# A change to a kernel

A Trainium2 kernel in Tile. Each change is traced through the code before it is run; then its result is given, and at the end why.

## The inputs

From the reference program:

~~~python
kernel_name = 'mk_conv_attn_hybrid_d4_conv_nhwc256_0fd46f'
~~~

The reference program's inputs, by name, type and shape:

~~~text
x: float32 [4, 32, 32, 256]
L0_conv_ln1_g: float32 [256]
L0_conv_ln1_b: float32 [256]
L0_conv_w_in: float32 [256, 512]
L0_conv_b_in: float32 [512]
L0_conv_conv_w: float32 [3, 3, 1, 512]
L0_conv_conv_b: float32 [512]
L0_conv_w_x: float32 [512, 144]
L0_conv_w_dt: float32 [16, 512]
L0_conv_dt_bias: float32 [512]
L0_conv_A_log: float32 [512, 64]
L0_conv_D_skip: float32 [512]
L0_conv_ln2_g: float32 [512]
L0_conv_ln2_b: float32 [512]
L0_conv_w_out: float32 [512, 256]
L0_conv_b_out: float32 [256]
L1_conv_w1: float32 [1, 1, 256, 128]
L1_conv_b1: float32 [128]
L1_conv_g1: float32 [128]
L1_conv_be1: float32 [128]
L1_conv_m1: float32 [128]
L1_conv_v1: float32 [128]
L1_conv_w2: float32 [3, 3, 4, 128]
L1_conv_b2: float32 [128]
L1_conv_g2: float32 [128]
L1_conv_be2: float32 [128]
L1_conv_m2: float32 [128]
L1_conv_v2: float32 [128]
L1_conv_w3: float32 [1, 1, 128, 256]
L1_conv_b3: float32 [256]
L2_attn_edge_index: int32 [2, 69632]
L2_attn_Wq: float32 [256, 256]
L2_attn_bq: float32 [256]
L2_attn_Wk: float32 [256, 256]
L2_attn_bk: float32 [256]
L2_attn_Wv: float32 [256, 256]
L2_attn_bv: float32 [256]
L2_attn_Wo: float32 [256, 256]
L2_attn_bo: float32 [256]
L2_attn_gamma: float32 [256]
L2_attn_beta: float32 [256]
L2_ffn_router_w: float32 [8, 256]
L2_ffn_w1: float32 [8, 256, 256]
L2_ffn_b1: float32 [8, 256]
L2_ffn_w2: float32 [8, 256, 256]
L2_ffn_b2: float32 [8, 256]
L3_attn_W_in: float32 [256, 1024]
L3_attn_b_in: float32 [1024]
L3_attn_W_conv: float32 [512, 512]
L3_attn_b_conv: float32 [512]
L3_attn_A_log: float32 [512, 16]
L3_attn_W_bc: float32 [512, 32]
L3_attn_b_bc: float32 [32]
L3_attn_W_dt: float32 [512, 512]
L3_attn_b_dt: float32 [512]
L3_attn_W_out: float32 [512, 256]
L3_attn_b_out: float32 [256]
L3_ffn_gate_w: float32 [256, 8]
L3_ffn_gate_b: float32 [8]
L3_ffn_W1: float32 [8, 256, 512]
L3_ffn_b1: float32 [8, 512]
L3_ffn_W2: float32 [8, 512, 256]
L3_ffn_b2: float32 [8, 256]
~~~

## The kernel

This version passes the check below. Parts that the changes do not touch are left out, as marked.

~~~python
# ... lines 1 to 4 stand in the diff
from concourse.masks import make_block_diagonal, make_identity
F32 = mybir.dt.float32
BF16 = mybir.dt.bfloat16
I32 = mybir.dt.int32
AF = mybir.ActivationFunctionType
ALU = mybir.AluOpType
AX = mybir.AxisListType
PSUM = bass.MemoryType.PSUM
DRAM = bass.MemoryType.DRAM
P = 128
NB = 4
L = 1024
TB = L // P
C = 256
DI = 512
DC = DI // P
HEADS, HD = 8, 32
NEXP = 8
NEG = -1.0e30
SCATTERS = ((0, 64), (64, 96), (96, 160), (160, 288), (288, 544))
SCANS = ((0, 0), (0, 1), (3, 0), (0, 2), (3, 1), (0, 3), (3, 2), (3, 3))
# ... lines 26 to 33 stand in the diff
LATEST = 5
LEAD, LAG, TICKS = 0.0, 4.0, 2
VEC_PACKS = (
    (
        ("L0_conv_ln1_g", 2), ("L0_conv_ln1_b", 2), ("L0_conv_b_in", 4), ("L0_conv_conv_w", 36),
        ("L0_conv_conv_b", 4), ("L0_conv_dt_bias", 4), ("L0_conv_D_skip", 4), ("L0_conv_ln2_g", 4),
        ("L0_conv_ln2_b", 4), ("L1_conv_b1", 1), ("L1_conv_g1", 1), ("L1_conv_be1", 1),
# ... lines 41 to 51 left out
def matmul_us(out, lhsT=None, rhs=None, **_):
    if lhsT is None:
# ... lines 54 to 60 left out
def by_columns(per, fixed, of=0):
    def us(*args, **kw):
        x = args[of] if len(args) > of else next(iter(kw.values()))
        return fixed + per * 1e-3 * columns(x)
    return us
class Metered:
    COST = {
        "tensor": {"matmul": matmul_us, "transpose": lambda out, *_: 0.3},
        "vector": {
# ... lines 70 to 72 left out
            "reciprocal": by_columns(6.5, 0.1), "bn_stats": by_columns(1.3, 0.06, 1),
            "bn_aggr": lambda *_: 0.18,
        },
        "scalar": {"activation": by_columns(0.95, 0.18), "copy": by_columns(0.95, 0.18)},
        "gpsimd": {
            "tensor_tensor": by_columns(2.3, 0.06), "memset": by_columns(1.0, 0.1),
            "indirect_dma_start": lambda **_: 1.0,
# ... lines 80 to 83 left out
    def __getattr__(self, key):
        got = getattr(self.what, key)
        if self.name is None:
            return Metered(got, self.clock, key) if key in self.COST else got
        cost = self.COST[self.name].get(key)
        if cost is None:
            return got
        def run(*args, **kw):
# ... lines 92 to 97 stand in the diff
        self.out = out.rearrange("b h w c -> (b h w) c")
        nc = self.nc
        self.const = const = ctx.enter_context(tc.tile_pool(name="const", bufs=1))
        self.dram = ctx.enter_context(tc.tile_pool(name="dram", bufs=1, space=DRAM))
        self.ident = const.tile([P, P], F32, name="ident")
        make_identity(nc, self.ident)
        self.identb = const.tile([P, P], BF16, name="identb")
# ... lines 105 to 113 left out
        self.x0 = const.tile([P, TB, C], F32, name="x0")
        nc.sync.dma_start(self.x0, self.image(a["x"].rearrange("b h w c -> (b h w) c"), 0))
        self.w_in0 = self.weight(const, "L0_conv_w_in", 2)
        self.mem = {}
    def keep(self, key, shape, dtype=F32):
        self.mem[key] = self.dram.tile(
            shape, dtype, name="_".join(str(k) for k in key)
        )
        return self.mem[key]
    def side_psum(self, pool):
        self.psum, self.turn = pool, 0
    def ps(self, name, shape=(P, 512), dtype=F32):
        self.turn += 1
        tag, bufs = (("s", 2), ("s", 2), ("acc", 1))[self.turn % 3]
        return self.psum.tile(list(shape), dtype, tag=tag, name=name, bufs=bufs)
    def pipe(self, items, *steps, cost=1.0, cut=False):
        items = list(items)
        for tick in range(len(items) + len(steps) - 1):
            for s in reversed(range(len(steps))):
                if 0 <= tick - s < len(items):
                    steps[s](items[tick - s])
                    if cut and s:
                        yield cost
            yield cost if tick < len(items) else 0.5
    def load_vectors(self):
        nc, a = self.nc, self.a
        self.vec = {}
        with self.tc.tile_pool(name="vstage", bufs=1) as sp, self.tc.tile_pool(
            name="vpsum", bufs=1, space=PSUM
        ) as pp:
            for n, pack in enumerate(VEC_PACKS):
                rows = sum(k for _, k in pack)
                stage = sp.tile([rows, P], F32, name=f"vstage{n}")
                r = 0
                for name, k in pack:
# ... lines 149 to 155 left out
                    nc.sync.dma_start(stage[r : r + k, :], src)
                    r += k
                ps = pp.tile([P, rows], F32, name=f"vps{n}")
                nc.tensor.transpose(ps, stage, self.ident[:rows, :rows])
# ... lines 160 to 165 left out
    def rows(self, name):
        v = self.const.tile([P, C], F32, name="row_" + name)
        self.nc.sync.dma_start(v, self.a[name].rearrange("(o c) -> o c", o=1).to_broadcast([P, C]))
        return v
    def weight(self, pool, name, chunks, src=None):
        src = self.a[name] if src is None else src
        w = pool.tile([P, chunks, src.shape[-1]], F32, name="w_" + name)
        self.nc.sync.dma_start(w, src.rearrange("(k p) n -> p k n", p=P))
        return w
    def rstd(self, pool, var, eps, n, tag):
# ... lines 176 to 183 left out
        nc.vector.tensor_tensor(w, r, r, ALU.mult)
        nc.vector.tensor_tensor(w, w, v, ALU.mult)
        nc.vector.tensor_scalar(w, w, -0.5, 1.5, ALU.mult, ALU.add)
        nc.vector.tensor_tensor(r, r, w, ALU.mult)
# ... lines 188 to 190 left out
    def norm(self, pool, src, n, out, tag):
# ... lines 192 to 197 left out
        yield from self.pipe(range(n), stats, cost=0.8)
# ... lines 199 to 201 left out
        nc.vector.scalar_tensor_tensor(b, mv[:, :, 0], -1.0, r, ALU.mult, ALU.mult)
# ... lines 203 to 225 left out
        yield from self.pipe([(c, g) for c in range(2) for g in range(n // 4)], one, cost=0.8)
    def add_rows(self, dst, row, n):
        for j in range(0, n, 2):
            self.nc.gpsimd.tensor_tensor(
                dst[:, j : j + 2, :], dst[:, j : j + 2, :],
                row.unsqueeze(1).to_broadcast([P, 2, C]), ALU.add,
            )
            yield 0.6
# ... lines 234 to 238 left out
    def scan_setup(self, stage, psum, name, n):
# ... lines 240 to 244 left out
        for k in range(0, units, P):
            m = min(P, units - k)
            raw = stage.tile([m, P], F32, name=f"Ar{k}_" + name)
            nc.sync.dma_start(raw, flat[k : k + m, :])
            ps = psum.tile([P, P], F32, tag="pre", name="ps_A")
            nc.tensor.transpose(ps[:, :m], raw, self.ident[:m, :m])
            nc.scalar.activation(cols[:, k : k + m], ps[:, :m], AF.Exp)
        nc.vector.tensor_scalar(cols, cols, -1.0, None, ALU.mult)
# ... lines 253 to 259 left out
        mine = stage.tile([P, G], F32, name="mine_" + name)
        nc.vector.tensor_reduce(
            mine, self.ident.rearrange("p (g n) -> p g n", n=n), AX.X, ALU.add
# ... lines 263 to 268 left out
    def scans(self, mp, psum):
        nc = self.nc
        units = []
        for scan in SCANS:
            G = P // self.states[scan[0]]
            units += [
                (scan, d, c, i, j)
                for d in range(DC) for c in range(2) for i in range(32 // G) for j in range(2)
            ]
        chunks, rows, waiting = {}, {}, []
        state = {}
        y = None
        def chunk(k):
            if k >= len(units):
                return
            scan, d, c, i, j = units[k]
            if (c, i, j) != (0, 0, 0):
                return
            n = self.states[scan[0]]
            self.need(scan, d)
            if d == 0:
                bct = self.mem["bc", *scan]
# ... lines 291 to 296 left out
                rows[scan] = pair
            S = mp.tile([3 * 32, 4, L], BF16, tag="S", name="S", bufs=2)
            for s in range(3):
                nc.sync.dma_start(
                    S[32 * s : 32 * s + 32, :, :],
                    self.mem["parts", *scan, d][s].rearrange("(j p) t -> p j t", p=32),
                )
            chunks[scan, d] = S
        def chunks_ahead(k):
            if k + AHEAD < len(units) and units[k + AHEAD][2:] == (0, 0, 0):
                waiting.append(k + AHEAD)
            while waiting:
                scan, d = units[waiting[0]][:2]
                if waiting[0] - k > LATEST and ("parts", *scan, d) not in self.ready:
                    break
                chunk(waiting.pop(0))
        def load(k):
            if k >= len(units):
                return
            scan, d, c, i, j = units[k]
            n = self.states[scan[0]]
            G = P // n
            a = mp.tile([P, L], F32, tag="dA", name="dA", bufs=5)
            for g in range(G):
                r = 64 * c + 32 * j + G * i + g
                nc.sync.dma_start(
                    a[g * n : (g + 1) * n, :],
                    self.mem["dt", *scan, d][r : r + 1, :].to_broadcast([n, L]),
                )
            state[k] = a
        def decay(k):
            if k >= len(units):
                return
            scan, d, c, i, j = units[k]
            G = P // self.states[scan[0]]
            col = (d * P + 64 * c + 32 * j) // G + i
            nc.scalar.activation(
                state[k], state[k], AF.Exp, scale=self.tables[scan[0]][0][:, col : col + 1]
            )
        def first(k):
            if k >= len(units):
                return
            scan, d, c, i, j = units[k]
            spread = self.tables[scan[0]][1]
            G = P // self.states[scan[0]]
            ps = psum.tile([P, L], F32, tag="x", name="ps_rep", bufs=2)
            for g in range(2):
                cols = slice(g * 512, (g + 1) * 512)
                nc.tensor.matmul(
                    ps[:, cols], lhsT=spread[:, i, :], rhs=chunks[scan, d][:, 2 * c + j, cols],
# ... lines 347 to 349 left out
        def pair(k):
            nonlocal y
            scan, d, c, i, j = units[k]
            n = self.states[scan[0]]
            per = 32 * n // P
            collect = self.tables[scan[0]][2]
# ... lines 356 to 362 left out
                        y[at : at + 32, :], lhsT=collect[:, i, :],
                        rhs=h[j][:, g * 512 : (g + 1) * 512],
                        start=(i == 0), stop=(i == per - 1), tile_position=(0, at),
                    )
            if i == per - 1:
                yo = mp.tile([P, 512], F32, tag="yo", name="yo", bufs=2)
                nc.scalar.copy(yo, y)
# ... lines 370 to 377 stand in the diff
            load(k)
        decay(0)
        decay(1)
        first(0)
        for k in range(len(units) + 4):
            chunks_ahead(k)
            load(k + 4)
            first(k + 1)
            decay(k + 2)
            if k < len(units):
                a, inp = state.pop(k)
                B, Cm = rows[units[k][0]]
                nc.vector.tensor_tensor(inp, inp, B, ALU.mult)
            yield
            if k < len(units):
                h = mp.tile([P, L], F32, tag="h", name="h", bufs=5)
                nc.vector.tensor_tensor_scan(h, a, inp, 0.0, ALU.mult, ALU.add)
                nc.gpsimd.tensor_tensor(h, h, Cm, ALU.mult)
# ... lines 396 to 399 left out
    def need(self, scan, d):
        late = False
        while ("parts", *scan, d) not in self.ready:
            if self.advance() is None:
                raise RuntimeError(f"{scan} waits for a stage that waits for it")
            late = True
            for _ in range(0 if self.sorted else SORTS):
                next(self.mask_work, None)
        if late:
# ... lines 409 to 427 stand in the diff
        ) as psum, tc.tile_pool(name="sdps", bufs=1, space=PSUM) as side, tc.manual_schedule():
            self.side_psum(side)
            self.mask_work, self.sorted = self.mask_prepare(), False
            clock = self.clock = dict.fromkeys(Metered.COST, 0.0)
            self.nc = Metered(nc, clock)
            for n, _ in enumerate(self.scans(mp, psum)):
                if n % 2:
                    next(self.mask_work, None)
                now = clock["vector"]
                for e in clock:
                    clock[e] = max(clock[e], now - LAG)
                for _ in range(TICKS):
                    if max(clock.values()) > clock["vector"] + LEAD or self.advance() is None:
                        break
            while self.advance() is not None:
# ... lines 443 to 452 stand in the diff
            self.keep(("dt", *key, d), [P, L])
            self.keep(("parts", *key, d), [3, P, L], BF16)
        got = {}
        def tile2(tag, bufs):
            return fp.tile([P, 512], F32, tag="sp_" + tag, name="sp_" + tag, bufs=bufs)
        def project(item):
# ... lines 459 to 465 stand in the diff
            nc.scalar.activation(e, e, AF.Exp, scale=-1.0)
            nc.scalar.activation(ps, e, AF.Identity, bias=1.0)
            nc.scalar.activation(l, ps, AF.Ln)
            got[item] = r, e, ps, l
        def add(item):
            d, g = item
            r, e, one, l = got[item]
            nc.vector.scalar_tensor_tensor(e, one, -1.0, e, ALU.add, ALU.subtract)
# ... lines 474 to 492 stand in the diff
            nc.sync.dma_start(
                self.mem["parts", *key, d][:, :, g * 512 : (g + 1) * 512].rearrange("s p t -> p s t"), X
            )
# ... lines 496 to 502 stand in the diff
        w_out = self.weight(st, "L0_conv_w_out", DC)
        self.bout0 = self.rows("L0_conv_b_out")
        ps = psum.tile([P, C], F32, tag="pre", name="ps_b")
        for d in range(DC):
            nc.tensor.matmul(
                ps,
                lhsT=vec["L0_conv_ln2_b"][:, d : d + 1].to_broadcast([P, P]),
                rhs=w_out[:, d, :],
# ... lines 511 to 513 left out
        nc.vector.tensor_tensor(self.bout0, self.bout0, ps, ALU.add)
        for d in range(DC):
            nc.vector.tensor_scalar(
                w_out[:, d, :], w_out[:, d, :], vec["L0_conv_ln2_g"][:, d : d + 1], None, ALU.mult
# ... lines 518 to 520 left out
        ps = psum.tile([P, C], F32, tag="pre", name="ps_m")
        for d in range(DC):
            nc.tensor.matmul(
                ps, lhsT=mean, rhs=w_out[:, d, :], start=(d == 0), stop=(d == DC - 1)
            )
        nc.vector.tensor_tensor(
            w_out, w_out, ps.unsqueeze(1).to_broadcast([P, DC, C]), ALU.subtract
        )
        nc.sync.dma_start(self.keep(("w_out0",), [P, DC, C]), w_out)
    def front(self, b):
        nc, tc, vec = self.nc, self.tc, self.vec
        R, N = 16, 64
        key = (0, b)
        with tc.tile_pool(name=f"f{b}", bufs=1, side="right") as op:
            w_x = self.weight(op, "L0_conv_w_x", DC)
# ... lines 536 to 538 left out
            with tc.tile_pool(name=f"fa{b}", bufs=1, side="right") as fp:
                if b == 0:
                    x = self.x0
                else:
                    x = fp.tile([P, TB, C], F32, name="x0")
# ... lines 544 to 555 left out
                def inward(item):
# ... lines 557 to 593 left out
                    if k == 8:
# ... lines 595 to 598 left out
                        if g == 1:
                            nc.sync.dma_start(self.keep(("u", *key, d), [P, L]), u[:, d, :])
# ... lines 601 to 604 left out
                yield from self.pipe(items, inward, cost=2.3)
            with tc.tile_pool(name=f"fb{b}", bufs=1, side="right") as fp:
                dtr = fp.tile([R, 1, L], F32, name="dtr")
                bct = fp.tile([P, L], F32, name="bct")
                def low(item):
# ... lines 610 to 612 left out
                    if i == 0:
                        self.mm(ps[:R, :], lambda k: w_x[:, k, :R], u, DC, cols)
                        nc.scalar.copy(dtr[:, 0, cols], ps[:R, :])
                    else:
                        self.mm(ps, lambda k: w_x[:, k, R:], u, DC, cols)
                        nc.scalar.copy(bct[:, cols], ps)
                yield from self.pipe([(g, i) for g in range(2) for i in range(2)], low, cost=3.4)
                nc.sync.dma_start(self.keep(("bc", *key), [P, L]), bct)
                yield from self.steps(
                    fp, key, lambda k, d: w_dt[:, d * P : (d + 1) * P], dtr, 1,
                    vec["L0_conv_dt_bias"], u,
# ... lines 624 to 654 stand in the diff
                got[j] = ps = self.ps("ps_yt")
                for d in range(DC):
                    nc.tensor.transpose(
                        ps[:, d * P : (d + 1) * P], y[:, d, j * P : (j + 1) * P], self.ident
                    )
            def stats(j):
                st = sp.tile([P, 6], F32, tag="b0st", name="b0st", bufs=2)
                nc.vector.bn_stats(st, got.pop(j))
                nc.vector.bn_aggr(mv[:, j, :], st)
            yield from self.pipe(range(TB), turn, stats, cost=1.0)
            r = self.rstd(sp, mv[:, :, 1], 1e-5, TB, "b0")
            yield 0.8
            def project(j):
                got[j] = ps = self.ps("ps_o")
                for d in range(DC):
                    nc.tensor.matmul(
                        ps[:, :C], lhsT=y[:, d, j * P : (j + 1) * P], rhs=w_out[:, d, :],
                        start=(d == 0), stop=(d == DC - 1),
                    )
            def add(j):
                nc.vector.scalar_tensor_tensor(
                    tb[:, j, :], got.pop(j)[:, :C], r[:, j : j + 1], tb[:, j, :], ALU.mult, ALU.add
                )
            yield from self.pipe(range(TB), project, add, cost=1.7)
    def prepare1(self, st, psum):
# ... lines 680 to 689 left out
        for g in range(3):
# ... lines 691 to 698 left out
            nc.vector.tensor_tensor(
# ... lines 700 to 702 left out
                ALU.mult,
# ... lines 704 to 706 left out
        for i in "12":
# ... lines 708 to 710 left out
            nc.vector.reciprocal(inv, sd)
            nc.vector.tensor_tensor(inv, inv, vec["L1_conv_g" + i], ALU.mult)
            s = self.const.tile([P, 1], F32, name="shift" + i)
            nc.vector.tensor_tensor(s, vec["L1_conv_b" + i], vec["L1_conv_m" + i], ALU.subtract)
            nc.vector.scalar_tensor_tensor(s, s, inv, vec["L1_conv_be" + i], ALU.mult, ALU.add)
            self.scale1.append(inv)
            self.shift1.append(s)
    def layer1(self, b, tb):
        nc, tc = self.nc, self.tc
        with tc.tile_pool(name=f"l1{b}", bufs=1, side="right") as fp:
            w1 = self.weight(fp, "L1_conv_w1", 2, self.a["L1_conv_w1"].rearrange("i j c m -> (i j c) m"))
            w3 = fp.tile([P, C], F32, name="w3")
            nc.sync.dma_start(w3, self.a["L1_conv_w3"].rearrange("i j c m -> (i j c) m"))
            w2 = fp.tile([P, 9, P], F32, name="w2_")
            nc.sync.dma_start(w2, self.mem[("w2",)])
# ... lines 726 to 728 left out
            yield from self.turned(tb, TB, xT)
            yield from self.add_rows(tb, self.b3, TB)
# ... lines 731 to 739 left out
            yield from self.pipe(range(2), down, cost=1.7)
# ... lines 741 to 760 left out
            yield from self.pipe([(g, k) for g in range(2) for k in range(3)], conv, cost=2.6)
            def up(j):
                got[j] = ps = self.ps("ps_h3", (P, 2, C))
# ... lines 764 to 768 left out
            def add(j):
                tj = tb[:, 2 * j : 2 * j + 2, :]
                nc.vector.tensor_tensor(tj, got.pop(j), tj, ALU.add)
                nc.scalar.activation(tj, tj, AF.Relu)
            yield from self.pipe(range(TB // 2), up, add, cost=1.0)
    def mask_prepare(self):
# ... lines 775 to 777 left out
        full, rest = divmod(ne, P)
        self.mask = self.ctx.enter_context(
            tc.tile_pool(name="maskd", bufs=1, space=DRAM)
# ... lines 781 to 784 left out
        self.more = self.const.tile([1, len(SCATTERS)], I32, name="morei")
        with tc.tile_pool(name="mprep", bufs=1) as mp:
# ... lines 787 to 790 left out
            for a in range(2):
                raw = mp.tile([P, full + 1, P], I32, tag="raw", name="raw", bufs=2)
# ... lines 793 to 834 left out
            nc.vector.tensor_reduce(top, ps[:1, :], AX.X, ALU.max)
            more = mp.tile([1, len(SCATTERS)], F32, name="more")
            for i, (first, _) in enumerate(SCATTERS):
                nc.vector.tensor_scalar(more[:, i : i + 1], top, float(first), None, ALU.is_gt)
            nc.vector.tensor_copy(self.more, more)
# ... lines 840 to 846 left out
            nc.vector.tensor_scalar(lin, order, 0.0, 2.0 * L * L, ALU.is_le, ALU.mult)
# ... lines 848 to 852 left out
    def scatter(self):
# ... lines 854 to 864 left out
        for i, (first, end) in enumerate(SCATTERS):
# ... lines 866 to 870 left out
            go = nc.gpsimd.value_load(self.more[:, i : i + 1], min_val=0, max_val=1)
# ... lines 872 to 878 left out
        nc.gpsimd.dma_start(
            self.keep(("maskT",), [TB, P, L], BF16),
# ... lines 881 to 883 left out
    def prepare2(self, st, psum):
        nc, vec = self.nc, self.vec
        self.gamma, self.beta, self.bo = (self.rows("L2_attn_" + n) for n in ("gamma", "beta", "bo"))
        wo = self.weight(st, "L2_attn_Wo", 2)
        ps = psum.tile([P, C], F32, tag="pre", name="ps_bo")
        for k in range(2):
            nc.tensor.matmul(
                ps, lhsT=vec["L2_attn_bv"][:, k : k + 1].to_broadcast([P, P]), rhs=wo[:, k, :],
# ... lines 892 to 896 left out
        nc.vector.tensor_scalar(self.bq, vec["L2_attn_bq"], self.isq, None, ALU.mult)
        self.byhead = self.const.tile([P, 4], F32, name="byhead")
        nc.vector.tensor_reduce(
            self.byhead, self.ident.rearrange("p (h d) -> p h d", d=HD), AX.X, ALU.add
# ... lines 901 to 905 left out
    def attention(self, b, tb):
        nc, tc, vec = self.nc, self.tc, self.vec
        with tc.tile_pool(name=f"at{b}", bufs=1, side="right") as op:
            xa = op.tile([P, TB, C], F32, name="xa")
            qT = op.tile([P, 2, L], F32, name="qT")
            kT = op.tile([P, 2, L], F32, name="kT")
            v = op.tile([P, TB, C], F32, name="v")
            mT = op.tile([P, 2, L], BF16, name="mT")
            wo = self.weight(op, "L2_attn_Wo", 2)
            with tc.tile_pool(name=f"aa{b}", bufs=1, side="right") as fp:
                wq, wk, wv = (self.weight(fp, "L2_attn_" + n, 2) for n in ("Wq", "Wk", "Wv"))
                xT = fp.tile([P, 2, L], F32, name="xTa")
                yield from self.norm(fp, tb, TB, xa, "lnt")
                yield from self.turned(xa, TB, xT)
                def project(item):
# ... lines 921 to 927 left out
                yield from self.pipe(
                    [
                        (w, dst, bias, sc, c, g)
                        for w, dst, bias, sc in (
                            (wq, qT, self.bq, self.isq), (wk, kT, vec["L2_attn_bk"], 1.0)
# ... lines 933 to 935 left out
                    project, cost=1.7,
                )
                def values(j):
                    ps = self.ps("ps_v", (P, 2, C))
# ... lines 940 to 946 left out
                    nc.scalar.copy(v[:, 2 * j : 2 * j + 2, :], ps)
                yield from self.pipe(range(TB // 2), values, cost=1.7)
            yield from self.add_rows(xa, self.bo, TB)
            yield from self.add_rows(tb, self.beta, TB)
            with tc.tile_pool(name=f"ab{b}", bufs=1, side="right") as fp:
                yield from self.shift(fp, qT, kT, mT)
            with tc.tile_pool(name=f"ac{b}", bufs=1, side="right") as fp:
# ... lines 954 to 974 stand in the diff
        n2 = self.ps("ps_n2", (P, 2, TB * HEADS))
        for i, x in enumerate((qT, kT)):
            sq = fp.tile([P, 2, L], F32, tag="sq", name="sq")
            for c in range(2):
                nc.scalar.activation(sq[:, c, :], x[:, c, :], AF.Square)
                yield 0.5
# ... lines 981 to 988 left out
        nc.vector.tensor_reduce(top, n2, AX.X, ALU.max)
# ... lines 990 to 995 left out
        nc.vector.tensor_reduce(most, ps[:1], AX.X, ALU.max)
        nc.vector.tensor_tensor(most[:, 0:1], most[:, 0:1], most[:, 1:2], ALU.mult)
        nc.vector.tensor_scalar(most[:, 0:1], most[:, 0:1], SAFE * SAFE, None, ALU.is_lt)
        nc.vector.tensor_scalar(most[:, 0:1], most[:, 0:1], -1.0, 1.0, ALU.mult, ALU.add)
# ... lines 1000 to 1009 left out
        for arm in tc.Switch(go, 2):
            if arm == 1:
                for _ in self.row_max(fp, qT, kT, mT):
                    pass
        self.clock.update(clock)
        yield 1.0
    def row_max(self, fp, qT, kT, mT):
        nc = self.nc
        mask = fp.tile([P, TB, L], BF16, name="mask")
        nc.sync.dma_start(mask, self.mem[("maskT",)].rearrange("j p f -> p j f"))
# ... lines 1020 to 1022 left out
        got = {}
        yield 1.0
        def scores(item):
            nb, hp, g = item
            cols = slice(g * 512, (g + 1) * 512)
            got[item] = two = [self.ps("ps_sn") for _ in range(2)]
            for i in range(2):
                rows = slice(64 * (hp % 2) + 32 * i, 64 * (hp % 2) + 32 * i + 32)
                nc.tensor.matmul(
                    two[i], lhsT=qT[rows, hp // 2, nb * P : (nb + 1) * P],
                    rhs=kT[rows, hp // 2, cols], start=True, stop=False,
# ... lines 1034 to 1041 left out
        def largest(item):
            nb, hp, g = item
            two = got.pop(item)
            for i in range(2):
                h = 2 * hp + i
                nc.vector.tensor_reduce(mx[:, nb, h, g : g + 1], two[i], AX.X, ALU.max)
        yield from self.pipe(
            [(nb, hp, g) for nb in range(TB) for hp in range(4) for g in range(2)],
            scores, largest, cost=1.4,
        )
        m = fp.tile([P, TB, HEADS], F32, name="mneg")
        nc.vector.tensor_reduce(m, mx, AX.X, ALU.max, negate=True)
        for s in range(3):
            nc.vector.tensor_copy(m3[:, :, :, s], m)
            if s < 2:
                nc.vector.tensor_tensor(m, m, m3[:, :, :, s], ALU.subtract)
        yield 1.0
        def turn(item):
# ... lines 1060 to 1067 left out
            nc.scalar.copy(mT[:, c, g * 512 : (g + 1) * 512], ps)
        yield from self.pipe([(c, g) for c in range(2) for g in range(2)], turn, cost=0.8)
    def heads(self, fp, raw, sums, qT, kT, v, maskT, mT, nh, hp):
        nc = self.nc
        qs = slice(nh * 512, (nh + 1) * 512)
        c, at = hp // 2, 64 * (hp % 2)
        acc = self.psum.tile([P, 512], F32, tag="acc", name="ps_at", bufs=1)
        got = {}
        def scores(kb):
            two = [self.psum.tile([P, 512], F32, tag="s", name="ps_sc", bufs=2) for _ in range(2)]
            rows = [slice(at + 32 * i, at + 32 * i + 32) for i in range(2)]
            for i in range(2):
                nc.tensor.matmul(
                    two[i], lhsT=kT[rows[i], c, kb * P : (kb + 1) * P], rhs=qT[rows[i], c, qs],
                    start=True, stop=False,
                )
            for i in range(2):
                nc.tensor.matmul(
                    two[i], lhsT=self.onesb[rows[i], :], rhs=mT[rows[i], c, qs],
                    start=False, stop=False,
                )
            for i in range(2):
                nc.tensor.matmul(
                    two[i], lhsT=self.identb, rhs=maskT[:, kb, qs], start=False, stop=True
                )
            got[kb] = p = fp.tile([P, 2, 512], F32, tag="p", name="p", bufs=3)
            for i in range(2):
                nc.scalar.activation(p[:, i, :], two[i], AF.Exp)
        def values(kb):
            p = got.pop(kb)
            for i in range(4):
                h = 2 * hp + i % 2
                nc.tensor.matmul(
                    acc[32 * i : 32 * i + 32, :],
                    lhsT=v[:, kb, h * HD : (h + 1) * HD] if i < 2 else self.ones,
                    rhs=p[:, i % 2, :],
                    start=(kb == 0), stop=(kb == TB - 1), tile_position=(0, 32 * i),
                )
        yield from self.pipe(range(TB), scores, values, cost=1.3, cut=True)
        nc.scalar.copy(raw[at : at + 64, c, :], acc[:64, :])
        nc.scalar.copy(sums[at : at + 64, c, :], acc[64:, :])
    def attended(self, fp, tb, nh, att, xa, wo):
        nc = self.nc
        y = fp.tile([P, 4, C], F32, tag="y", name="y_at")
        got = {}
        def project(j):
            got[j] = ps = self.ps("ps_wo", (P, 2, C))
            for i in range(2):
                m = 2 * j + i
                for k in range(2):
                    nc.tensor.matmul(
                        ps[:, i, :], lhsT=att[:, k, m * P : (m + 1) * P], rhs=wo[:, k, :],
                        start=(k == 0), stop=(k == 1),
                    )
        def add(j):
            m = nh * 4 + 2 * j
            nc.vector.tensor_tensor(y[:, 2 * j : 2 * j + 2, :], got.pop(j), xa[:, m : m + 2, :], ALU.add)
        yield from self.pipe(range(2), project, add, cost=1.7)
        yield from self.norm(fp, y, 4, y, "lny")
        for j in range(0, 4, 2):
            yj, tj = y[:, j : j + 2, :], tb[:, nh * 4 + j : nh * 4 + j + 2, :]
            nc.gpsimd.tensor_tensor(yj, yj, self.gamma.unsqueeze(1).to_broadcast([P, 2, C]), ALU.mult)
            yield 0.6
            nc.gpsimd.tensor_tensor(tj, tj, yj, ALU.add)
            yield 0.6
    def prepare_moe(self, st, psum):
# ... lines 1134 to 1137 left out
        ):
            wr = self.const.tile([P, 2, NEXP], F32, name=f"wr{which}")
            if a[router].shape[0] == NEXP:
                raw = st.tile([NEXP, C], F32, name=f"raw{which}")
# ... lines 1142 to 1158 left out
    def moe(self, which, b, tb):
# ... lines 1160 to 1165 left out
        with tc.tile_pool(name=f"m{which}{b}", bufs=1, side="right") as op:
# ... lines 1167 to 1175 left out
            with tc.tile_pool(name=f"mg{which}{b}", bufs=1, side="right") as gp:
# ... lines 1177 to 1211 left out
                def last(j):
                    got[j] = ps = self.ps("ps_b2", (P, 2, C))
                    for i in range(2):
                        m = 2 * j + i
                        nc.tensor.matmul(
                            ps[:, i, :], lhsT=cT[:, m * P : (m + 1) * P], rhs=self.b2[which],
                            start=True, stop=True,
                        )
                def add(j):
                    tj = tb[:, 2 * j : 2 * j + 2, :]
                    nc.vector.tensor_tensor(tj, got.pop(j), tj, ALU.add)
# ... lines 1223 to 1271 left out
    def route(self, gp, lg, cw, renorm):
# ... lines 1273 to 1276 left out
        def tile2(tag):
            return gp.tile([P, TB], F32, tag=tag, name=tag)
# ... lines 1279 to 1282 left out
        nc.vector.tensor_tensor(lg, lg, wide(mx), ALU.subtract)
        nc.scalar.activation(lg, lg, AF.Exp)
        yield 0.5
        sm = tile2("r_sm")
        nc.vector.tensor_reduce(sm, lg, AX.X, ALU.add)
        nc.vector.reciprocal(sm, sm)
        nc.vector.tensor_tensor(lg, lg, wide(sm), ALU.mult)
        yield 0.5
        def best(probs, tag):
            top = tile2(tag + "_m")
            nc.vector.tensor_reduce(top, probs, AX.X, ALU.max)
            hot = tile3(tag)
            nc.vector.tensor_tensor(hot, probs, wide(top), ALU.is_equal)
            nc.vector.tensor_tensor(
                hot, hot, self.order.unsqueeze(1).to_broadcast(full), ALU.mult
            )
            nc.vector.tensor_reduce(top, hot, AX.X, ALU.max)
# ... lines 1300 to 1303 left out
        rest = tile3("r_rest")
        nc.vector.scalar_tensor_tensor(rest, one, -2.0, lg, ALU.mult, ALU.add)
        two = best(rest, "r_two")
        yield 0.8
        nc.vector.tensor_tensor(one, one, two, ALU.add)
        nc.vector.tensor_tensor(cw, lg, one, ALU.mult)
        if renorm:
            nc.vector.tensor_reduce(sm, cw, AX.X, ALU.add)
            nc.vector.tensor_scalar(sm, sm, 1e-12, None, ALU.max)
            nc.vector.reciprocal(sm, sm)
            nc.vector.tensor_tensor(cw, cw, wide(sm), ALU.mult)
        yield 0.5
    def front3(self, b, tb):
        nc, tc, vec = self.nc, self.tc, self.vec
        N = 16
        key = (3, b)
        with tc.tile_pool(name=f"g{b}", bufs=1, side="right") as op:
            u = op.tile([P, DC, L], F32, name="u3")
            w_dt = self.weight(op, "L3_attn_W_dt", DC)
            w_bc = self.weight(op, "L3_attn_W_bc", DC)
            bbc = op.tile([2 * N, 1], F32, name="bbc")
            nc.sync.dma_start(bbc, self.a["L3_attn_b_bc"].rearrange("(p o) -> p o", o=1))
            with tc.tile_pool(name=f"ga{b}", bufs=1, side="right") as fp:
                xm = fp.tile([P, DC, L], F32, name="xm")
                w_cv = self.weight(fp, "L3_attn_W_conv", DC)
                with tc.tile_pool(name=f"gb{b}", bufs=1, side="right") as ip:
                    w_in = self.weight(ip, "L3_attn_W_in", 2)
                    xn = ip.tile([P, TB, C], F32, name="xn3")
                    xT = ip.tile([P, 2, L], F32, name="xT3")
                    yield from self.norm(ip, tb, TB, xn, "ln3")
                    yield from self.turned(xn, TB, xT)
                    nc.sync.dma_start(self.keep(("t", b), [P, TB, C]), tb)
# ... lines 1336 to 1344 left out
                    yield from self.pipe(halves, main, cost=1.7)
# ... lines 1346 to 1364 left out
                    def store(item):
# ... lines 1366 to 1369 left out
                    yield from self.pipe(halves, gate, silu, store, cost=1.7)
# ... lines 1371 to 1386 left out
                yield from self.pipe(halves, conv, silu, cost=3.4)
            with tc.tile_pool(name=f"gc{b}", bufs=1, side="right") as fp:
                bct = fp.tile([2 * N, L], F32, name="bct3")
                def low(g):
# ... lines 1391 to 1394 left out
                yield from self.pipe(range(2), low, cost=3.4)
                nc.sync.dma_start(self.keep(("bc", *key), [2 * N, L]), bct)
                yield from self.steps(
                    fp, key, lambda k, d: w_dt[:, k, d * P : (d + 1) * P], u, DC,
                    vec["L3_attn_b_dt"], u,
                )
    def back3(self, b, tb):
# ... lines 1402 to 1420 stand in the diff
                for i in range(2):
                    m = 2 * j + i
                    for d in range(DC):
                        nc.tensor.matmul(
                            ps[:, i, :], lhsT=y[:, d, m * P : (m + 1) * P], rhs=w_out[:, d, :],
                            start=(d == 0), stop=(d == DC - 1),
                        )
            def add(j):
                tj = tb[:, 2 * j : 2 * j + 2, :]
                nc.vector.tensor_tensor(tj, got.pop(j), tj, ALU.add)
            yield from self.pipe(range(TB // 2), project, add, cost=3.4)
    def prepare(self):
        nc, tc = self.nc, self.tc
        with tc.tile_pool(name="prep", bufs=1, side="right") as st, tc.tile_pool(
            name="preps", bufs=2, space=PSUM
# ... lines 1436 to 1446 left out
    def middle(self, b):
        with self.tc.tile_pool(name=f"t{b}", bufs=1, side="right") as tp:
            tb = tp.tile([P, TB, C], F32, name="tb")
            yield from self.back0(b, tb)
            yield from self.layer1(b, tb)
            yield from self.attention(b, tb)
            yield from self.moe(2, b, tb)
            yield from self.front3(b, tb)
    def last(self, b):
        with self.tc.tile_pool(name=f"e{b}", bufs=1, side="right") as tp:
            tb = tp.tile([P, TB, C], F32, name="tb")
            yield from self.back3(b, tb)
            yield from self.moe(3, b, tb)
            self.nc.sync.dma_start(self.image(self.out, b), tb)
            yield 1.0
# ... lines 1462 to 1467 left out
_INS = [
# ... lines 1469 to 1477 left out
    "L3_attn_W_bc", "L3_attn_b_bc", "L3_attn_W_dt", "L3_attn_b_dt", "L3_attn_W_out",
# ... lines 1479 to 1481 left out
def kernel(**inputs):
    import numpy as np
    import concourse.bacc as bacc
    from concourse.bass_utils import run_bass_kernel_spmd
# ... lines 1486 to 1493 left out
    out = nc.dram_tensor("out_0_dram", (NB, 32, 32, C), F32, kind="ExternalOutput").ap()
# ... lines 1495 to 1498 left out
~~~

## The check

Each version is built for the chip and then run in the instruction-level simulator with its race detector on. The run must end, and the outputs must be finite and agree with the reference within bounds. A version can fail by a data race, a semaphore race, a deadlock, NaN or inf, wrong values, a read of memory that it has not written, or a refusal by the build. The simulator fills memory that was never written with NaN and refuses most reads of bytes that still belong to an earlier tile. Tile gives a tile its slot at its first write; tiles of one tag take their slots in the order in which the code first writes them, while other ready work may be reordered; a deadlock over slots is found when the kernel is built.

## Change 1, to the kernel above

~~~diff
--- before.py
+++ after.py
@@ -1,4 +1,5 @@
 from contextlib import ExitStack
+from itertools import chain
 import concourse.bass as bass
 import concourse.tile as tile
 from concourse import mybir
@@ -26,8 +27,9 @@
 STAGES = (
     ("front", 0, None), ("front", 1, None), ("front", 2, None), ("front", 3, None), ("middle", 0, (0, 0)),
     ("middle", 1, (0, 1)), ("middle", 2, (0, 2)), ("middle", 3, (0, 3)), ("last", 0, (3, 0)),
-    ("last", 1, (3, 1)), ("last", 2, (3, 2)),
+    ("last", 1, (3, 1)), ("last", 2, (3, 2)), ("last", 3, (3, 3)),
 )
+EARLY = 1
 SAFE = 40.0
 SORTS = 2
 AHEAD = 12
@@ -92,6 +94,8 @@
             self.clock[self.name] += cost(*args, **kw)
             return got(*args, **kw)
         return run
+class Wait(tuple):
+    pass
 class Hybrid:
     def __init__(self, ctx, tc, a, out):
         self.ctx, self.tc, self.nc, self.a = ctx, tc, tc.nc, a
@@ -370,8 +374,8 @@
                 to = self.keep(("y", *scan, d, c), [64, L])
                 for g in range(2):
                     nc.sync.dma_start(to[:, g * 512 : (g + 1) * 512], yo[64 * g : 64 * g + 64, :])
-                if d == DC - 1 and c == 1:
-                    self.done.add(scan)
+                if c == 1:
+                    self.done.add((scan, d))
         for k in range(AHEAD):
             chunk(k)
         for k in range(4):
@@ -409,19 +413,24 @@
             self.clock.update(dict.fromkeys(self.clock, max(self.clock.values())))
     def advance(self):
         if self.stage is None:
-            can = [x for x in self.todo if x[2] is None or x[2] in self.done]
+            can = [x for x in self.todo if x[2] is None or (x[2], EARLY) in self.done]
             if not can:
                 return None
             self.todo.remove(can[0])
             self.stage = getattr(self, can[0][0])(can[0][1])
+        if self.wait and self.wait not in self.done:
+            return None
+        self.wait = None
         cost = next(self.stage, None)
         if cost is None:
             self.stage = None
             return 0.0
+        if isinstance(cost, Wait):
+            self.wait = tuple(cost)
         return cost
     def run(self):
         self.done, self.ready = set(), set()
-        self.todo, self.stage = list(STAGES), None
+        self.todo, self.stage, self.wait = list(STAGES), None, None
         nc, tc = self.nc, self.tc
         with tc.tile_pool(name="scan", bufs=1) as mp, tc.tile_pool(
             name="scps", bufs=1, space=PSUM
@@ -443,10 +452,6 @@
                 pass
             self.nc = nc
         assert not self.todo
-        with tc.tile_pool(name="lps", bufs=2, space=PSUM) as pp:
-            self.side_psum(pp)
-            for _ in self.last(NB - 1):
-                pass
     def steps(self, fp, key, w, src, chunks, bias, u):
         nc = self.nc
         for d in range(DC):
@@ -459,7 +464,7 @@
             d, g = item
             got[item] = ps = self.ps("ps_dt")
             self.mm(ps, lambda k: w(k, d), src, chunks, slice(g * 512, (g + 1) * 512))
-            r, e, l = (tile2(t, n) for t, n in (("r", 3), ("e", 2), ("l", 3)))
+            r, e, l = (tile2(t, n) for t, n in (("r", 5), ("e", 3), ("l", 5)))
             nc.scalar.activation(r, ps, AF.Relu, bias=bias[:, d : d + 1])
             nc.scalar.activation(e, ps, AF.Abs, bias=bias[:, d : d + 1])
             self.log_table()
@@ -474,19 +479,26 @@
             nc.gpsimd.tensor_tensor(l, l, e, ALU.subtract)
             nc.gpsimd.tensor_tensor(r, l, r, ALU.add)
             nc.gpsimd.tensor_tensor(l, r, u[:, d, g * 512 : (g + 1) * 512], ALU.mult)
-        def split(item):
+        def high(item):
             d, g = item
             r, _, _, x = got[item]
             nc.sync.dma_start(self.mem["dt", *key, d][:, g * 512 : (g + 1) * 512], r)
-            X = fp.tile([P, 3, 512], BF16, tag="parts", name="parts", bufs=3)
-            rest = tile2("x", 2)
+            X = fp.tile([P, 3, 512], BF16, tag="parts", name="parts", bufs=5)
             nc.scalar.copy(X[:, 0, :], x)
-            nc.vector.tensor_tensor(rest, x, X[:, 0, :], ALU.subtract)
-            nc.scalar.copy(X[:, 1, :], rest)
-            got[item] = rest, X
+            got[item] = x, X
+        def rest(item):
+            x, X = got[item]
+            left = tile2("x", 3)
+            nc.gpsimd.tensor_tensor(left, x, X[:, 0, :], ALU.subtract)
+            got[item] = left, X
+        def middle(item):
+            left, X = got[item]
+            nc.scalar.copy(X[:, 1, :], left)
+        def wait(item):
+            pass
         def low(item):
-            rest, X = got[item]
-            nc.gpsimd.tensor_tensor(X[:, 2, :], rest, X[:, 1, :], ALU.subtract)
+            left, X = got[item]
+            nc.gpsimd.tensor_tensor(X[:, 2, :], left, X[:, 1, :], ALU.subtract)
         def store(item):
             d, g = item
             _, X = got.pop(item)
@@ -496,7 +508,8 @@
             if g == 1:
                 self.ready.add(("parts", *key, d))
         yield from self.pipe(
-            [(d, g) for d in range(DC) for g in range(2)], project, add, split, low, store, cost=3.0
+            [(d, g) for d in range(DC) for g in range(2)],
+            project, wait, add, high, rest, middle, low, store, cost=3.0,
         )
     def prepare0(self, st, psum):
         nc, vec = self.nc, self.vec
@@ -624,31 +637,39 @@
                 )
     def image(self, flat, b):
         return flat[b * L : (b + 1) * L, :].rearrange("(j p) c -> p j c", p=P)
-    def scanned(self, pool, key):
-        y = pool.tile([P, DC, L], F32, name="y_back")
-        for d in range(DC):
-            for c in range(2):
-                self.nc.sync.dma_start(y[64 * c : 64 * c + 64, d, :], self.mem["y", *key, d, c])
-        return y
+    def scanned(self, key, y, d):
+        yield Wait((key, d))
+        for c in range(2):
+            self.nc.sync.dma_start(y[64 * c : 64 * c + 64, d, :], self.mem["y", *key, d, c])
     def back0(self, b, tb):
         nc, tc, vec = self.nc, self.tc, self.vec
         with tc.tile_pool(name=f"k{b}", bufs=1, side="right") as sp:
             nc.sync.dma_start(tb, self.image(self.a["x"].rearrange("b h w c -> (b h w) c"), b))
-            y = self.scanned(sp, (0, b))
+            y = sp.tile([P, DC, L], F32, name="y_back")
             u = sp.tile([P, DC, L], F32, name="u_back")
-            for d in range(DC):
+            w_out = sp.tile([P, DC, C], F32, name="w_out0")
+            def fetch(d):
                 nc.sync.dma_start(u[:, d, :], self.mem["u", 0, b, d])
-            w_out = sp.tile([P, DC, C], F32, name="w_out0")
-            nc.sync.dma_start(w_out, self.mem[("w_out0",)])
-            yield 2.0
-            yield 2.0
-            yield from self.add_rows(tb, self.bout0, TB)
-            for d in range(DC):
+                yield from self.scanned((0, b), y, d)
+            def skip(d):
                 nc.vector.scalar_tensor_tensor(
                     y[:, d, :], u[:, d, :], vec["L0_conv_D_skip"][:, d : d + 1], y[:, d, :],
                     ALU.mult, ALU.add,
                 )
+            yield 1.0
+            yield from fetch(0)
+            yield from self.add_rows(tb, self.bout0, TB)
+            nc.sync.dma_start(w_out, self.mem[("w_out0",)])
+            for d in range(1, DC):
+                yield from fetch(d)
+                for _ in range(4):
+                    yield 0.5
+                skip(d - 1)
                 yield 1.3
+            for _ in range(4):
+                yield 0.5
+            skip(DC - 1)
+            yield 1.3
             mv = sp.tile([P, TB, 2], F32, name="b0mv")
             got = {}
             def turn(j):
@@ -954,21 +975,31 @@
                 maskT = fp.tile([P, TB, L], BF16, name="maskT")
                 nc.sync.dma_start(maskT, self.mem[("maskT",)].rearrange("j p f -> p j f"))
                 yield 1.0
+                def divided(raw, sums, c):
+                    nc.vector.reciprocal(sums[:, c, :], sums[:, c, :])
+                    yield 2.0
+                    nc.gpsimd.tensor_tensor(raw[:, c, :], raw[:, c, :], sums[:, c, :], ALU.mult)
+                    yield 0.5
+                then = iter(())
                 for nh in range(2):
                     raw, sums = (
-                        fp.tile([P, 2, 512], F32, tag=t, name=t) for t in ("raw", "sums")
+                        fp.tile([P, 2, 512], F32, tag=t, name=t, bufs=2) for t in ("raw", "sums")
                     )
                     for hp in range(4):
-                        yield from self.heads(fp, raw, sums, qT, kT, v, maskT, mT, nh, hp)
+                        for n, cost in enumerate(
+                            self.heads(fp, raw, sums, qT, kT, v, maskT, mT, nh, hp)
+                        ):
+                            yield cost
+                            if n >= 3:
+                                more = next(then, None)
+                                if more is not None:
+                                    yield more
+                        yield from then
                         if hp % 2:
-                            c = hp // 2
-                            nc.vector.reciprocal(sums[:, c, :], sums[:, c, :])
-                            yield 2.0
-                            nc.gpsimd.tensor_tensor(
-                                raw[:, c, :], raw[:, c, :], sums[:, c, :], ALU.mult
-                            )
-                            yield 0.5
-                    yield from self.attended(fp, tb, nh, raw, xa, wo)
+                            then = divided(raw, sums, hp // 2)
+                        if hp == 3:
+                            then = chain(then, self.attended(fp, tb, nh, raw, xa, wo))
+                yield from then
     def shift(self, fp, qT, kT, mT):
         nc, tc = self.nc, self.tc
         nc.vector.memset(mT, 0.0)
@@ -1402,19 +1433,28 @@
         nc, tc = self.nc, self.tc
         with tc.tile_pool(name=f"h{b}", bufs=1, side="right") as sp:
             nc.sync.dma_start(tb, self.mem["t", b])
-            y = self.scanned(sp, (3, b))
+            y = sp.tile([P, DC, L], F32, name="y_back")
             gate = sp.tile([P, DC, L], F32, name="gate_back")
-            for d in range(DC):
+            def fetch(d):
                 nc.sync.dma_start(gate[:, d, :], self.mem["gate", b, d])
-            w_out = self.weight(sp, "L3_attn_W_out", DC)
-            yield 2.0
-            yield 2.0
-            for d in range(DC):
+                yield from self.scanned((3, b), y, d)
+            def gated(d):
                 for g in range(2):
                     cols = slice(g * 512, (g + 1) * 512)
                     nc.gpsimd.tensor_tensor(y[:, d, cols], y[:, d, cols], gate[:, d, cols], ALU.mult)
                     yield 0.8
+            yield 1.0
+            yield from fetch(0)
+            w_out = self.weight(sp, "L3_attn_W_out", DC)
             yield from self.add_rows(tb, self.bout3, TB)
+            for d in range(1, DC):
+                yield from fetch(d)
+                for _ in range(4):
+                    yield 0.5
+                yield from gated(d - 1)
+            for _ in range(4):
+                yield 0.5
+            yield from gated(DC - 1)
             got = {}
             def project(j):
                 got[j] = ps = self.ps("ps_o3", (P, 2, C))
~~~

### Trace

1. The diff, hunk by hunk.
   - Imports `chain`.
   - `STAGES` gains `("last", 3, (3, 3))`; `EARLY = 1`.
   - Class `Wait(tuple)`.
   - `pair(k)` adds `(scan, d)` to `self.done` at every d with c == 1.
   - `advance` starts stages at `(x[2], EARLY)` and holds on `self.wait`; the separate `lps` PSUM pool and the trailing `last(NB - 1)` go.
   - `steps`: tags sp_r 3→5, sp_e 2→3, sp_l 3→5, sp_x 2→3, parts 3→5; nine pipe stages, with the subtraction for `left` moved to gpsimd.
   - `scanned` becomes a generator over one d; `back0` fetches and skips per d.
   - `attention`: `raw` and `sums` get bufs=2; `divided` and `attended` are interleaved into the next `heads`.
   - `back3`: per-d fetch and gate.

2. `done` and `Wait`. `pair` stores y with `to = self.keep(("y", *scan, d, c), ...)` and its DMAs, then adds `(scan, d)` when c == 1. Units run c = 0 before c = 1, so both keys exist before `scanned` reads `self.mem["y", *key, d, c]`. The yielded `Wait((key, d))` becomes the tuple `(key, d)`, the same form that `done` holds. The DMA reading the DRAM tile is traced after the writing DMAs, so Tile orders the pair. This closes.

3. Can `need` raise because `advance` returns None during a Wait? SCANS: (0,0),(0,1),(3,0),(0,2),(3,1),(0,3),(3,2),(3,3). For (3,0), the open stage is middle 0, waiting at most on (0,0) d=3. A forced chunk is at most 5 units ahead, inside (0,1), so (0,0) is done. For (3,1), forced late in (0,2), middle 1 waits on (0,1), which is done. For (3,2), forced late in (0,3), a `last` 0 or 1 waits on (3,0) or (3,1), both finished; middle 2 waits on (0,2), finished. For (3,3), forced late in (3,2), middle 3 waits on (0,3), finished; `last` 2 can start only with middle 3 already out of `todo` and `self.stage` None. No stage waits for itself. After the scans all keys are done and the closing `while` drains the rest, `last` 3 included. It closes.

4. `steps`, nine stages: project, wait, add, high, rest, middle, low, store (eight with `wait` used once). Lifetimes in ticks from project = 0: r is read in high (3); l in rest (4); e is last read in add (2); X is made at 3 and stored at 7. The pipe runs later stages first. X: store(i) at tick i+7 precedes high(i+4) at i+7, so four X are live and bufs is 5. l: tick i+4 `rest(i)` precedes project(i+4), so four of 5. r: four of 5 likewise. e: add(i) at i+2 precedes project(i+2), so two of 3. left: made at 4, read at 6, two of 3.
   PSUM: ps_dt is held from project to add, now two ticks. Tags turn s, s, acc; project(i) and project(i+1) are live when add(i) at tick i+2 is emitted before project(i+2). Two live tiles never exceed two "s" plus one "acc"; the same tag "acc" recurs only after three turns. This closes.
   gpsimd operands `x`, `X[:, 0, :]` and `left` are all SBUF, which is legal; a GPSIMD operand in PSUM would not be. `self.mem["dt"...]` gets r before `store` adds to `ready`.

5. `back0` and `back3`. u and y halves for d are fetched before `skip(d - 1)`; after the loop `skip(3)`. So d = 0, 1, 2, 3 are each skipped once. `w_out` is loaded before `project`. In `back3`, `gated(0..3)` all run. `bout0` and `bout3` rows are added once. Values agree.

6. `attention`: data. `divided(raw, sums, c)` takes its tiles as arguments, so rebinding at nh = 1 does no harm. `divided(…, 0)` touches column c = 0 while hp = 2 writes c = 1. At hp = 3 the divided part for c = 1 precedes `attended` in the chain. The values are right.

7. `attention`: PSUM. `heads` takes `acc` with tag "acc", bufs=1, first written in `values(0)` and read only by the two `scalar.copy` after `values(7)`. What does `attended` take? `self.ps("ps_wo", (P, 2, C))`, whose tag is `(("s", 2), ("s", 2), ("acc", 1))[self.turn % 3]`. Pipe with cut, for nh = 1, hp = 0:
   - n=0 scores(0); n=1 values(0), acc slot taken; n=2 scores(1)
   - n=3 values(1), then reciprocal
   - n=4 scores(2), then the multiply
   - n=5 values(2), then `divided` ends and the chain emits project(0)
   - n=6 scores(3), then add(0) and project(1)
   - n=7 values(3), then add(1).

   Both ps_wo tiles fall inside the life of `acc`.

8. If one of them draws "acc": its first matmul needs the single slot still owned by `ps_at`. That slot is released after the copies, which need `values(3)` to `values(7)`, later matmuls on the same TensorE queue. The Trainium skill's TensorE page states that matmuls start and complete in program order. Under `tc.manual_schedule()` the later values cannot pass, and those matmuls accumulate into the very tile. That is a cycle.

9. Does a turn land on "acc"? `heads` does not move `self.turn`; the two ps_wo use t+1 and t+2. Only t % 3 == 2 avoids residue 2. This has to hold for all four batches. Between attentions the count advances by known parts, such as 16 in `back0` and 128 in `row_max` scores, plus calls in `moe` and others in lines left out. The total cannot be formed. Avoiding it needs both the phase and the period to fit, roughly one chance in nine without further knowledge.

10. If both draw "s": project(0) holds one of two "s" slots, and scores(3) at n=6 wants two before add(0) is emitted. The second waits for add(0) on VectorE. add(0) needs only its own matmuls, but it stands behind any scan multiply emitted in between, which may need a `first` matmul queued behind scores(3). With one scan step between, the multiply uses an earlier `first`; with several, this closes a second cycle. It is possible, not certain. In the version before, `attended` ran alone after `heads` had copied `acc`.

11. SBUF grows by 18 KiB in `steps` and 8 KiB in attention per partition; the totals depend on omitted lines and are not formed.

12. Ranking: the "acc" draw of ps_wo inside a live `ps_at` comes first, found when the kernel is built; the "s" wait is second. Stage waits, values and operands close. The forecast is a slot deadlock, with the turn count as the remaining doubt.

Verdict before the run: it deadlocks (chance of passing: 27 in 100).

### Result

The version deadlocked.

~~~text
DeadlockException: Deadlock detected!
Tile dA_18154 (needed by I-18155, InstDMACopy from kernel.py::326) is waiting for a slot of tag 'dA' (without tag= or offset=, a tile's tag is its name) of pool 'scan' (bufs=5); all of that tag's slots are held by dA_17988, dA_18019, dA_18049, dA_18081, dA_18119.
Tile ps_wo_18110 (needed by I-18111, InstMatmult from kernel.py::95) is waiting for a slot of tag 'acc' of pool 'sdps' (bufs=1); all of that tag's slots are held by ps_at_18000.
If the tiles on a line above must be live at the same time, raise bufs= for their tag or give some of them another tag.
  line 1535, in kernel: with tile.TileContext(nc) as tc:
~~~

## Trying a fix

Steps 7 to 9 found this: `ps_wo_18110` is the `self.ps("ps_wo", ...)` draw landing on 'acc', bufs=1, held by `ps_at_18000`. The full 'dA' tag, bufs=5, is the scan side stalled. Step 10's wait over "s" must be closed too.

~~~diff
--- before.py
+++ after.py
@@ -1143,5 +1143,5 @@
         got = {}
         def project(j):
-            got[j] = ps = self.ps("ps_wo", (P, 2, C))
+            got[j] = ps = self.psum.tile([P, 2, C], F32, tag="s", name="ps_wo", bufs=2)
             for i in range(2):
                 m = 2 * j + i
@@ -1154,5 +1154,8 @@
             m = nh * 4 + 2 * j
             nc.vector.tensor_tensor(y[:, 2 * j : 2 * j + 2, :], got.pop(j), xa[:, m : m + 2, :], ALU.add)
-        yield from self.pipe(range(2), project, add, cost=1.7)
+        for j in range(2):
+            project(j)
+            add(j)
+            yield 1.7
         yield from self.norm(fp, y, 4, y, "lny")
         for j in range(0, 4, 2):
~~~

`ps_wo` never asks for "acc". Each `add(j)` now follows `project(j)` before any yield, so the release of its "s" slot rests only on work already emitted, and later `scores` cannot block it. The interleaving with `heads` stays. Two fewer turns per `attended` shift later `self.ps` tags; printed users keep at most two such tiles, but left-out lines, the SBUF total and a hidden fault elsewhere remain doubts. Chance of passing: 77 in 100.

The patched version passed the check.

The run confirms that fixed "s" tiles and `project`/`add` pairs emitted before each yield cure the build's deadlock; the patched version was not run on a chip. The interleaving with `heads` stays; `add(0)` is now emitted before its yield, and `project(1)` after it. No run tested either hunk alone, so the pairing for step 10's wait is not proven necessary.

## Why change 1 failed

The deciding rule is the check's: a tile takes its slot at its first write, and tiles of one tag are first written in the order of the code. The wait for the slot closes into a cycle because the matmuls and copies that would free it are written after `ps_wo`'s first matmul, and under `tc.manual_schedule()` they do not pass it. Where such work may be reordered, the same draw need not deadlock. Before change 1, `attended` ran only after `heads` had emitted both copies of `acc`, so `ps_wo` could draw "acc" with nothing of `ps_at` left to emit.

On a chip. The build stops while the instructions are being ordered, so no program exists and nothing reaches a chip.

The trace in hindsight. The forecast was right, and step 7 decided it by placing both `ps_wo` tiles inside the life of `acc`.

Step 4 is false twice. "nine stages" (also in step 1) should be eight. "r: four of 5 likewise" should be three, since `high(i)` at tick i+3 precedes `project(i+3)`. Neither changes a verdict.

Step 9's "one chance in nine" is a guess over left-out turn counts. Step 8 rested on builder behaviour under `manual_schedule()`, which the result bears out.

No message shows step 10's second cycle over "s", and it stays unproven: the patched version leaves no `ps_wo` awaiting its `add` across a yield. It keeps `EARLY`, `Wait` and the eight-stage pipe, so its pass bears out that steps 2 to 4 close, and that the SBUF growth of step 11 fits.

To carry over. When a generator is interleaved into a loop that holds a `bufs=1` PSUM accumulator, list every tile the inserted steps allocate, including those whose tag comes from a rotating counter, and, where the work that frees the slot may not pass the request as here, check that none can ask for the accumulator's tag before its last matmul and copy are written.
